# Windowed neighbour graph convolution, bidirectional row LSTM, normalised projection and residual

A Trainium2 kernel in raw Bass, and a series of changes to it. Each change is traced through the code, then its result is given.

Five engine programs run side by side and are ordered only by named semaphores. A first phase computes fc1 in 16 chunks; then 32 groups of eight 64-node windows pass through keys, top-k, one-hot gathers, GELU, maxima, fc2 and a residual sum, with each engine's `turn` working on several neighbouring groups at once and most tiles holding two slots. Activation's `copy_ab` and Pool's `split_ab` turn each group's edge products into three bf16 parts in `ab3`, which PE gathers with one-hot matmuls. The sums go to DRAM through `store_x1` and, as a high and a low part, into `xh_hi` and `xh_lo`, over which a 32-step scan runs from both ends of the rows. A projection, batch statistics, ReLU and a last addition of `x1r`, a view of `middle` placed over part of `xh_lo`, give the output.

## The inputs

The reference program's inputs, by name, type and shape:

~~~text
x: float32 [16, 48, 32, 32]
L0_conv_fc1_w: float32 [48, 48]
L0_conv_fc1_b: float32 [48]
L0_conv_fc1_s: float32 [48]
L0_conv_fc1_t: float32 [48]
L0_conv_ew: float32 [96, 96]
L0_conv_eb: float32 [96]
L0_conv_es: float32 [96]
L0_conv_et: float32 [96]
L0_conv_fc2_w: float32 [48, 96]
L0_conv_fc2_b: float32 [48]
L0_conv_fc2_s: float32 [48]
L0_conv_fc2_t: float32 [48]
L1_conv_w_f: float32 [192, 96, 3, 3]
L1_conv_b_f: float32 [192]
L1_conv_w_b: float32 [192, 96, 3, 3]
L1_conv_b_b: float32 [192]
L1_conv_w_proj: float32 [48, 96]
L1_conv_gamma: float32 [48]
L1_conv_beta: float32 [48]
~~~

## The kernel

This version passes the check below. Parts that the changes do not touch are left out, as marked.

~~~python
from contextlib import ExitStack
import concourse.bass as bass
from concourse import mybir
F32 = mybir.dt.float32
F32R = mybir.dt.float32r
U16 = mybir.dt.uint16
BF16 = mybir.dt.bfloat16
ALU = mybir.AluOpType
ACT = mybir.ActivationFunctionType
AX_X = mybir.AxisListType.X
P = 128
B, C, H, W = 16, 48, 32, 32
O = 2 * C
WS = 8
NODES = WS * WS
K = 9
PAIRS = B // 2
WROWS = H // WS
GROUPS = WROWS * PAIRS
WIN = 2 * (W // WS)
GN = WIN * NODES
HG = GN // 2
CHUNK = 512
CHUNKS = GROUPS * HG // CHUNK
HALF = 64
TOP = HALF + C
E9 = NODES * K
SLOT = (W + 1) * B + 2
TAPS = 3
BX = B // 2
NX = BX * W
EPS = 1e-5
LOWEST = -3.0e38
def split(t):
    return t.rearrange("p (h n) -> p h n", h=2)
def build(nc, xs, xrow, w1, ones_sel, col1, jcol, wedge, edge_scale, edge_shift, ident9, w2, col2,
          wl, wp, gb, comb, out):
    y_d = nc.dram_tensor("y_d", [2, C, 3, GROUPS * HG], F32, kind="Internal").ap()
    nr_d = nc.dram_tensor("nr_d", [3, CHUNKS, 2, 2, HG], F32, kind="Internal").ap()
    idx_d = nc.dram_tensor("idx_d", [GROUPS, WIN, NODES, K], U16, kind="Internal").ap()
    x1_d = nc.dram_tensor("x1_d", [H, C, B, W], F32, kind="Internal").ap()
    hist_d = nc.dram_tensor("hist_d", [H, 2, C, B, W], F32, kind="Internal").ap()
    with ExitStack() as ctx:
        def sem(name):
            return ctx.enter_context(nc.semaphore(name))
        def sb_in(stack):
            return lambda name, shape, dt: stack.enter_context(nc.sbuf_tensor(name, shape, dt))
        sb = sb_in(ctx)
        xh_hi = sb("xh_hi", [P, H, SLOT], F32R)
        with ExitStack() as sx:
            before_middle = sb_in(sx)("before_middle", [P, H // 4, SLOT], F32)
            middle = sb_in(sx)("middle", [P, H // 2, SLOT], F32)
        x1r = middle[:, :, 0:B * W]
        xh_lo = sb("xh_lo", [P, H, SLOT], F32R)
        with ExitStack() as s01:
# ... lines 56 to 108 left out
            wl_lo = a("wl_lo", [P, 2, 2, TAPS, TOP], F32R)
            ti = a("ti", [P, 2, NX], F32)
            tf = a("tf", [P, 2, NX], F32)
            tg = a("tg", [P, 2, NX], F32)
            to = a("to", [P, 2, NX], F32)
            cu = a("cu", [P, 2, NX], F32)
            cv = a("cv", [P, 2, NX], F32)
            c2 = a("c2", [P, 2, NX], F32)
            tc = a("tc", [P, 2, NX], F32)
            hp = a("hp", [O, 2, 2, B * W], F32)
            y_sb = a("y_sb", [P, H // 2, B * W], F32)
        pz = ctx.enter_context(nc.psum_tensor("pz", [P, 4, 512], F32))
        ps = [ctx.enter_context(nc.psum_tensor(f"ps{i}", [P, 512], F32)) for i in range(4)]
        p_fc1 = (ps[0], ps[1], ps[3])
        p_nrm = ps[2]
        p_keys = ps[0]
        p_ab = ps[1:3]
        p_fc2 = ps[3]
        p_comb = ps[2]
        names = """consts0 consts1 x_in0 x_in1 x_in2 t1_ready fc1_done y_ready y_sq_ready nrm_done
            y_hi_ready y_split y_stored0 y_stored1 y_stored2 nrm_ready norm_parts nrows_ready nrows_stored
            zeros_set pads_set own_loaded edge_parts edge_w own_set
            y_loaded0 y_loaded1 x_loaded0 x_loaded1 xres_loaded0 xres_loaded1 xn_ready keys_done
            topk_parts topk_done idx_stored0 idx_stored1 idx_here0 idx_here1 onehots ab_mm ab_copied
            ab_part ab_rest ab_split z_done gelus maxed fc2_done z2_ready x1_sum x1_hi x1_split
            x1_stored0 x1_stored1 sp_passed pool_passed dve_passed
            wl_loaded wl_scaled wl_split scan_init gates tanh_if tanh_go cells cell_parts tanh_c
            h2_ready h_hi h_lo hist0 hist1 consts2 wp_ready hp_loaded0 hp_loaded1 y_mm y_kept y_stats
            fold comb_mm stat x1r_pads x1r_loaded relus summed outs""".split()
        S = {n: sem(n) for n in names}
        block = ctx.enter_context(nc.Block())
        def reg(v, lo, n):
            return slice(v + lo, v + lo + n) if isinstance(v, int) else bass.ds(v + lo, n)
        def later(v, n=1):
            return not isinstance(v, int) or v >= n
        def nth(j, b, k):
            return j * 2 + (b + k), (b + k) % 2, j + (b + k) // 2
        def exists(g):
            return not isinstance(g, int) or 0 <= g < GROUPS
        def turns(engine, turn):
            for b in range(2):
                turn(0, b)
            with engine.Fori(1, GROUPS // 2 - 2) as j:
                for b in range(2):
                    turn(j, b)
            for j in (GROUPS // 2 - 2, GROUPS // 2 - 1):
                for b in range(2):
                    turn(j, b)
        def passed(engine, name):
            engine.sem_inc(S[name], 1)
        def one_row(t, i):
            return t[:, reg(i, 0, 1)].rearrange("p o n -> p (o n)")
        def chunks(engine, chunk):
            def three(j):
                for k in (1, 2, 3):
                    chunk(j * 3 + k, k % 3, j + k // 3)
            chunk(0, 0, 0)
            three(0)
            with engine.Fori(1, CHUNKS // 3 - 1) as j:
                three(j)
            three(CHUNKS // 3 - 1)
        def slots(t, g):
            wr, p = g // PAIRS, g % PAIRS
            return t[HALF:TOP, reg(wr * WS, 0, WS), 0:(W + 1) * B] \
                .rearrange("c r (h n) -> c h r n", h=2)[:, :, :, reg(p * (W + 1), 1, W)]
        def by_row(t):
            return t.rearrange("c (h r w) -> c h r w", h=2, w=W)
        def h_rows(t, row, x):
            at = (W + 1) * BX * x + 1
            return t[0:C, reg(row, 0, 1), at:at + (W + 1) * BX] \
                .rearrange("p o (b w) -> p (o b) w", w=W + 1)[:, :, 0:W]
        @block.sync
        def _(sp):
# ... lines 182 to 196 left out
            def store_y(c, b, n):
                sp.wait_ge(S["y_split"], c + 1)
                for h in range(2):
                    sp.dma_start(y_d[h, :, :, reg(c * CHUNK, 0, CHUNK)],
                                 y3[HALF * h:HALF * h + C, b].bitcast(F32)).then_inc(S[f"y_stored{b}"], 16)
# ... lines 202 to 206 left out
            sp.wait_ge(S["pads_set"], 4)
            def load_y(g, b, n):
                if later(g, 2):
                    sp.wait_ge(S["ab_mm"], g * 2 - 2)
                for form, at in ((1, 0), (2, HALF)):
                    sp.dma_start(split(y_hl[at:at + C, b].bitcast(F32)),
                                 y_d[:, :, form, reg(g * HG, 0, HG)].rearrange("h c n -> c h n")) \
                        .then_inc(S[f"y_loaded{b}"], 16)
            def load_whole(g, b):
                sp.dma_start(split(xl[0:C, b]), y_d[:, :, 0, reg(g * HG, 0, HG)].rearrange("h c n -> c h n")) \
                    .then_inc(S[f"x_loaded{b}"], 16)
            def load_norms(b, n):
                for q, dst in ((0, side[0:C, b]), (1, xl[HALF:HALF + 1, b]), (2, xr[HALF:HALF + 1, b])):
                    src = nr_d[q, reg(n, 0, 1), :, b]
                    if q == 0:
                        src = src.to_broadcast([C, 2, HG])
                    sp.dma_start(split(dst), src).then_inc(S[f"x_loaded{b}"], 16)
            def load_x(g, b, n):
                sp.wait_ge(S["keys_done"], g - 1)
                load_whole(g, b)
                load_norms(b, n)
            def load_xres(g, b, n):
                sp.dma_start(side[HALF:TOP, b], xrow[:, reg(g, 0, 1)].rearrange("c o n -> c (o n)")) \
                    .then_inc(S[f"xres_loaded{b}"], 16)
            def pass_idx(g, b, n):
                sp.wait_ge(S["topk_done"], g + 1)
                sp.dma_start(idx_d[reg(g, 0, 1)].rearrange("o (t s) n k -> (o s n) t k", s=2),
                             idx[:, b, :, 0:K]).then_inc(S[f"idx_stored{b}"], 16)
                sp.wait_ge(S[f"idx_stored{b}"], n * 16 + 16)
                sp.dma_start(ib[HALF * b:HALF * b + HALF],
                             idx_d[reg(g, 0, 1)].rearrange("o w n k -> o w (n k)")
                             .to_broadcast([HALF, WIN, E9])).then_inc(S[f"idx_here{b}"], 16)
            def store_x1(g, b, n):
                sp.wait_ge(S["x1_sum"], g + 1)
                wr = g // PAIRS
                p = g % PAIRS
                for h in range(2):
                    dst = x1_d[reg(wr * WS, 0, WS), :, reg(p, h * PAIRS, 1)]
                    sp.dma_start(dst.rearrange("r c o w -> c (r o) w"),
                                 x1[HALF:TOP, b].rearrange("c (h r w) -> c h r w", h=2, w=W)[:, h]) \
                        .then_inc(S[f"x1_stored{b}"], 16)
            for g in range(2):
                load_whole(g, g)
                load_y(g, g, 0)
            sp.wait_ge(S["nrows_ready"], 3)
            for q in range(3):
                sp.dma_start(nr_d[q].rearrange("c h g n -> (c h) (g n)"), nrows[:, q]) \
                    .then_inc(S["nrows_stored"], 16)
            sp.wait_ge(S["nrows_stored"], 48)
            for g in range(2):
                load_norms(g, 0)
            load_xres(0, 0, 0)
            pass_idx(0, 0, 0)
            load_x(2, 0, 1)
            load_y(2, 0, 1)
            pass_idx(1, 1, 0)
            load_x(3, 1, 1)
            def load_scan_weights():
                sp.wait_ge(S["ab_mm"], 2 * GROUPS)
                sp.wait_ge(S["keys_done"], GROUPS)
                sp.dma_start(wl_raw[:], wl).then_inc(S["wl_loaded"], 16)
            def turn(j, b):
                if isinstance(j, int) and nth(j, b, 0)[0] == GROUPS - 1:
                    load_scan_weights()
                for k, stage in ((4, load_x), (3, load_y), (2, pass_idx), (-1, store_x1), (1, load_xres)):
                    if exists(nth(j, b, k)[0]):
                        stage(*nth(j, b, k))
            turns(sp, turn)
            store_x1(GROUPS - 1, 1, GROUPS // 2 - 1)
            for b in range(2):
                sp.wait_ge(S[f"x1_stored{b}"], 32 * (GROUPS // 2))
            sp.dma_start(wp_sb[:], wp).then_inc(S["consts2"], 16)
            sp.dma_start(gb_sb[:], gb).then_inc(S["consts2"], 16)
            sp.dma_start(comb_sb[:], comb).then_inc(S["consts2"], 16)
            def store_h(s, x):
                sp.wait_ge(S["h2_ready"], s * 4 + (2 * x + 2))
                for d, row in ((0, s), (1, s * -1 + (H - 1))):
                    dst = hist_d[reg(row, 0, 1), d, :, BX * x:BX * x + BX].rearrange("o c b w -> (o c) (b w)")
                    sp.dma_start(dst, h2[:, x, d]).then_inc(S[f"hist{x}"], 16)
            def load_h(s, b):
                for x in range(2):
                    sp.wait_ge(S[f"hist{x}"], s * 32 + 32)
                    passed(sp, "sp_passed")
                if later(s, H // 2 + 2):
                    sp.wait_ge(S["y_mm"], s - (H // 2 + 1))
                for q, row in ((0, s), (1, s * -1 + (H - 1))):
                    sp.dma_start(hp[:, b, q], hist_d[reg(row, 0, 1)].rearrange("o d c b w -> (o d c) (b w)")) \
                        .then_inc(S[f"hp_loaded{b}"], 16)
            def step(s, b):
                for x in range(2):
                    store_h(s, x)
                if later(s, H // 2 + 1):
                    load_h(s - 1, 1 - b)
            step(0, 0)
            with sp.Fori(0, H // 4) as j:
                for b in range(2):
                    for x in range(2):
                        store_h(j * 2 + (1 + b), x)
            step(17, 1)
            with sp.Fori(0, H // 4 - 2) as j:
                for b in range(2):
                    step(j * 2 + (18 + b), b)
            sp.wait_ge(S["x1r_pads"], 1)
            sp.dma_start(x1r[0:C], x1_d[H // 2:H].rearrange("r c b w -> c r (b w)")).then_inc(S["x1r_loaded"], 16)
            with sp.Fori(0, H // 2) as i:
                sp.dma_start(x1r[HALF:TOP, reg(i, 0, 1)],
                             x1_d[reg(i * -1, H // 2 - 1, 1)].rearrange("r c b w -> c r (b w)")) \
                    .then_inc(S["x1r_loaded"], 16)
            step(30, 0)
            step(31, 1)
            load_h(31, 1)
            def store_out(i):
                sp.wait_ge(S["summed"], i + 1)
                for q, row in ((0, i + H // 2), (1, i * -1 + (H // 2 - 1))):
                    sp.dma_start(out[reg(row, 0, 1)].rearrange("o c b w -> (o c) (b w)"),
                                 one_row(y_sb, i)[HALF * q:HALF * q + C]).then_inc(S["outs"], 16)
            with sp.Fori(0, H // 2) as i:
                store_out(i)
            sp.wait_ge(S["outs"], 32 * H // 2)
        @block.tensor
        def _(pe):
            pe.wait_ge(S["consts0"], 48)
            def norms(c, b, first=False, last=False):
                pe.wait_ge(S["y_sq_ready"], c + 1)
                pe.matmul(p_nrm[0:2 * CHUNKS, :], sel_sb[:, c], y_sq[:, b], start=first, stop=last) \
                    .then_inc(S["nrm_done"], 1)
            def chunk(c, b, n):
                if c in (1, 3):
                    pe.wait_ge(S[f"x_in{1 + c // 3}"], 16)
                if later(n):
                    pe.wait_ge(S["y_sq_ready"], c - 2)
                pe.matmul(p_fc1[b][:, :], w1_sb[0:TOP, :], one_row(x_in, c)[0:TOP], start=True, stop=True) \
                    .then_inc(S["fc1_done"], 1)
                if later(c):
                    norms(c - 1, (b - 1) % 3, first=(c == 1))
            pe.wait_ge(S["x_in0"], 16)
            for c in range(CHUNKS):
                chunk(c, c % 3, c // 3)
            norms(CHUNKS - 1, (CHUNKS - 1) % 3, last=True)
            pe.wait_ge(S["edge_w"], 2)
            pe.wait_ge(S["nrm_ready"], 1)
            def keys(g, b, n):
                pe.wait_ge(S["xn_ready"], g + 1)
                if later(g):
                    pe.wait_ge(S["topk_parts"], g * 3 - 1)
                for w in range(WIN):
                    lo, at = NODES * w, NODES * (w // 2)
                    mm = pe.matmul(p_keys[HALF * (w % 2):HALF * (w % 2) + HALF, at:at + NODES],
                                   xl[0:HALF + 1, b, lo:lo + NODES], xr[0:HALF + 1, b, lo:lo + NODES],
                                   start=True, stop=True)
                mm.then_inc(S["keys_done"], 1)
            def edges(g, b, n):
                pe.wait_ge(S[f"y_loaded{b}"], n * 32 + 32)
                for k in range(2):
                    if later(g):
                        pe.wait_ge(S["ab_copied"], g * 2 + (k - 1))
                    for q in range(2):
                        at = 2 * NODES * (2 * k + q)
                        lhs = y_hl[:, b, at:at + 2 * NODES]
                        o = p_ab[k][:, 2 * O * q:2 * O * q + 2 * O]
                        pe.matmul(o, lhs, we_hi[:].rearrange("p a o -> p (a o)"), start=True, stop=False)
                        mm = pe.matmul(o, lhs, we_lo[:].rearrange("p a o -> p (a o)"), start=False, stop=True)
                    mm.then_inc(S["ab_mm"], 1)
            def gather(g, q, b):
                if q == 0:
                    pe.wait_ge(S["ab_split"], g + 1)
                pe.wait_ge(S["onehots"], g * 4 + (q + 1))
                for s in range(2):
                    w = 2 * q + s
                    if q > 0 or later(g):
                        pe.wait_ge(S["gelus"], g * 8 + (w - 1))
                    for h in range(2):
                        o = pz[0:O, 2 * s + h, 0:E9 // 2]
                        rhs = onehot[:, q % 2, s, h * (E9 // 2):(h + 1) * (E9 // 2)]
                        for part in range(3):
                            mm = pe.matmul(o, ab3[:, part, b, w], rhs, start=(part == 0), stop=(part == 2))
                    mm.then_inc(S["z_done"], 1)
            def fc2(g, b, n):
                pe.wait_ge(S["maxed"], g * 4 + 4)
                if later(g):
                    pe.wait_ge(S["z2_ready"], g)
                pe.matmul(p_fc2[HALF:TOP, :], w2_sb[:, :], hmax[:, b], start=True, stop=True) \
                    .then_inc(S["fc2_done"], 1)
            def turn(j, b):
                def gathers(*which):
                    for k, q in which:
                        g, buf, _ = nth(j, b, k)
                        if exists(g):
                            gather(g, q, buf)
                gathers((0, 2))
                if exists(nth(j, b, -1)[0]):
                    fc2(*nth(j, b, -1))
                gathers((0, 3))
                for k, stage in ((2, edges), (3, keys)):
                    if exists(nth(j, b, k)[0]):
                        stage(*nth(j, b, k))
                gathers((1, 0), (1, 1))
            keys(0, 0, 0)
            edges(0, 0, 0)
            keys(1, 1, 0)
            keys(2, 0, 1)
            edges(1, 1, 0)
            for q in range(2):
                gather(0, q, 0)
            turns(pe, turn)
            fc2(GROUPS - 1, 1, GROUPS // 2 - 1)
            pe.wait_ge(S["x1_split"], GROUPS)
            pe.wait_ge(S["wl_split"], 2)
            def gates(s, x):
                for m in range(2):
                    if later(s):
                        pe.wait_ge(S["tanh_go" if m else "tanh_if"], s * 8 + (4 * x - 4))
                    for d in range(2):
                        if m == 0 and later(s):
                            pe.wait_ge(S["h_hi"], s * 4 + (2 * x + d - 3))
                        row = s if d == 0 else s * -1 + (H - 1)
                        o = pz[0:TOP, 2 * x + m, NX * d:NX * d + NX]
                        n = 0
                        for src, wgt in ((xh_hi, wl_hi), (xh_hi, wl_lo), (xh_lo, wl_hi)):
                            if n == 6 and m == 0 and later(s):
                                pe.wait_ge(S["h_lo"], s * 4 + (2 * x + d - 3))
                            for t in range(TAPS):
# ... lines 429 to 432 left out
                                n += 1
                    mm.then_inc(S["gates"], 1)
            def project(i, b, n):
                pe.wait_ge(S[f"hp_loaded{b}"], n * 32 + 32)
                if later(i, 2):
                    pe.wait_ge(S["y_kept"], i - 1)
                for q in range(2):
                    mm = pe.matmul(ps[b][HALF * q:HALF * q + HALF, :], wp_sb[:, :], hp[:, b, q],
                                   start=True, stop=True)
                mm.then_inc(S["y_mm"], 1)
            def step(s, b):
                for x in range(2):
                    gates(s, x)
                if later(s, H // 2 + 2):
                    project(s - (H // 2 + 2), b, (s - (H // 2 + 2)) // 2)
            step(0, 0)
            with pe.Fori(0, H // 4) as j:
                for b in range(2):
                    for x in range(2):
                        gates(j * 2 + (1 + b), x)
            step(17, 1)
            pe.wait_ge(S["wp_ready"], 1)
            step(18, 0)
            step(19, 1)
            with pe.Fori(1, H // 4 - 2) as j:
                for b in range(2):
                    for x in range(2):
                        gates(j * 2 + (18 + b), x)
                    project(j * 2 + b, b, j)
            step(30, 0)
            step(31, 1)
            project(14, 0, 7)
            project(15, 1, 7)
            pe.wait_ge(S["fold"], 1)
            for q in range(2):
                mm = pe.matmul(p_comb[:, 4 * q:4 * q + 2], comb_sb[:, q], mv[:, :], start=True, stop=True)
            mm.then_inc(S["comb_mm"], 1)
        @block.scalar
        def _(act):
            act.wait_ge(S["t1_ready"], 2)
            def chunk(c, b, n):
                act.wait_ge(S["fc1_done"], c + 1)
                if later(n):
                    act.wait_ge(S[f"y_stored{b}"], n * 32)
                    act.wait_ge(S["nrm_done"], c - 2)
                act.activation(y3[:, b, 0].bitcast(F32), p_fc1[b][:, :], ACT.Identity, bias=t1[:, 1:2],
                               scale=col1_sb[:, 1:2]).then_inc(S["y_ready"], 1)
                act.activation(y_sq[:, b], p_fc1[b][:, :], ACT.Square, bias=t1[:, 1:2],
                               scale=col1_sb[:, 1:2]).then_inc(S["y_sq_ready"], 1)
# ... lines 482 to 485 left out
            act.wait_ge(S["nrows_stored"], 48)
            def copy_ab(g, b):
                for k in range(2):
                    act.wait_ge(S["ab_mm"], g * 2 + (k + 1))
                    if k == 0 and later(g):
                        act.wait_ge(S["ab_split"], g)
                    bank = p_ab[k][:, 0:4 * O].rearrange("p (q a o) -> p q a o", q=2, a=2)
                    to_windows = ab[:, 4 * k:4 * k + 4].rearrange("p (q s) o -> p q s o", s=2)
                    for s in range(2):
                        rows = slice(HALF * s, HALF * s + HALF)
                        act.activation(to_windows[0:HALF, :, s], bank[rows, :, 1], ACT.Copy)
                        ins = act.activation(to_windows[HALF:P, :, s], bank[rows, :, 0], ACT.Copy)
                    ins.then_inc(S["ab_copied"], 1)
                act.wait_ge(S["ab_copied"], g * 2 + 2)
                if later(g, 2):
                    act.wait_ge(S["z_done"], g * 8 - 8)
                act.activation(ab3[:, 0, b], ab[:], ACT.Copy).then_inc(S["ab_part"], 1)
            def gelu(g, q):
                for s in range(2):
                    act.wait_ge(S["z_done"], g * 8 + (2 * q + s + 1))
                    if q >= 2 or later(g):
                        act.wait_ge(S["maxed"], g * 4 + (q - 1))
                    act.activation(gel[:, q % 2, s].rearrange("p (h n) -> p h n", h=2),
                                   pz[0:O, 2 * s:2 * s + 2, 0:E9 // 2], ACT.Gelu).then_inc(S["gelus"], 1)
            def fc2_out(g):
                act.wait_ge(S["fc2_done"], g + 1)
                if later(g):
                    act.wait_ge(S["x1_sum"], g)
                act.activation(z2[HALF:TOP], p_fc2[HALF:TOP, :], ACT.Identity, bias=t2[HALF:TOP, 1:2],
                               scale=col2_sb[HALF:TOP, 1:2]).then_inc(S["z2_ready"], 1)
            def x1_high(g, b):
                act.wait_ge(S["x1_sum"], g + 1)
                act.activation(slots(xh_hi, g), by_row(x1[HALF:TOP, b]), ACT.Copy).then_inc(S["x1_hi"], 1)
            def turn(j, b):
                (g, _, _), next_, last = nth(j, b, 0), nth(j, b, 1), nth(j, b, -1)
                gelu(g, 1)
                gelu(g, 2)
                if exists(last[0]):
                    fc2_out(last[0])
                if exists(g - 2):
                    x1_high(*nth(j, b, -2)[0:2])
                gelu(g, 3)
                if exists(g + 2):
                    copy_ab(*nth(j, b, 2)[0:2])
                if exists(next_[0]):
                    gelu(next_[0], 0)
            act.wait_ge(S["own_set"], 4)
            act.wait_ge(S["zeros_set"], 4)
            copy_ab(0, 0)
            gelu(0, 0)
            copy_ab(1, 1)
            turns(act, turn)
            fc2_out(GROUPS - 1)
            x1_high(GROUPS - 2, 0)
            x1_high(GROUPS - 1, 1)
            act.wait_ge(S["scan_init"], 4)
            def tanh_gate(s, x, m, d, dst, at):
                act.activation(dst[HALF * d:HALF * d + C, x],
                               pz[at:at + C, 2 * x + m, NX * d:NX * d + NX], ACT.Tanh) \
                    .then_inc(S["tanh_go" if m else "tanh_if"], 1)
            def gate_i(s, x):
                act.wait_ge(S["gates"], s * 4 + (2 * x + 1))
                if later(s):
                    act.wait_ge(S["cell_parts"], s * 2 + (x - 1))
                for d in range(2):
                    tanh_gate(s, x, 0, d, ti, 0)
            def gate_f(s, x):
                for d in range(2):
                    tanh_gate(s, x, 0, d, tf, HALF)
            def gates_g_o(s, x):
                act.wait_ge(S["gates"], s * 4 + (2 * x + 2))
                if later(s):
                    act.wait_ge(S["h2_ready"], s * 4 + (2 * x - 2))
                for d in range(2):
                    tanh_gate(s, x, 1, d, tg, 0)
                for d in range(2):
                    tanh_gate(s, x, 1, d, to, HALF)
            def keep(i, b):
                act.wait_ge(S["y_mm"], i + 1)
                act.activation(one_row(y_sb, i), ps[b][:, :], ACT.Copy).then_inc(S["y_kept"], 1)
            def step(s, b, projects=False):
                for x in range(2):
                    gates_g_o(s, x)
                    act.wait_ge(S["cells"], s * 2 + (x + 1))
                    act.activation(tc[0:TOP, x], c2[0:TOP, x], ACT.Tanh, scale=0.5).then_inc(S["tanh_c"], 1)
                    more = x == 0 or not (isinstance(s, int) and s == H - 1)
                    following = (s, 1) if x == 0 else (s + 1, 0)
                    if more:
                        gate_i(*following)
                    for d, row in ((0, s + 1), (1, s * -1 + (H - 2))):
                        if isinstance(s, int) and s == H - 1:
                            break
                        act.wait_ge(S["h2_ready"], s * 4 + (2 * x + d + 1))
                        act.activation(h_rows(xh_hi, row, x), h2[:, x, d].rearrange("p (b w) -> p b w", w=W),
                                       ACT.Copy).then_inc(S["h_hi"], 1)
                    if more:
                        gate_f(*following)
                    if x == 0 and projects:
                        keep(s - (H // 2 + 3), 1 - b)
# ... lines 585 to 598 left out
            for i in range(13, H // 2):
                keep(i, i % 2)
            act.wait_ge(S["stat"], 3)
            act.activation(st[:, 3:4], st[:, 2:3], ACT.Sqrt).then_inc(S["stat"], 1)
            act.wait_ge(S["stat"], 8)
            with act.Fori(0, H // 2) as i:
                act.activation(one_row(y_sb, i), one_row(y_sb, i), ACT.Relu, bias=st[:, 7:8],
                               scale=st[:, 5:6]).then_inc(S["relus"], 1)
        @block.gpsimd
        def _(pool):
            for t in (xh_hi, xh_lo):
                pool.memset(t[:].bitcast(F32), 0.0).then_inc(S["zeros_set"], 1)
            pool.wait_ge(S["zeros_set"], 2)
            pool.memset(xh_hi[32:HALF].bitcast(F32), 1.0).then_inc(S["zeros_set"], 1)
            pool.wait_ge(S["zeros_set"], 3)
            pool.memset(xh_hi[32:C].bitcast(F32), 0.0).then_inc(S["zeros_set"], 1)
            pool.wait_ge(S["fc1_done"], CHUNKS)
            pool.memset(y_hl[32:HALF].bitcast(F32), 0.0).then_inc(S["pads_set"], 1)
            pool.memset(y_hl[96:P].bitcast(F32), 1.0).then_inc(S["pads_set"], 1)
            pool.memset(xl[32:HALF], 0.0).then_inc(S["pads_set"], 1)
            pool.memset(xr[32:HALF], 0.0).then_inc(S["pads_set"], 1)
            pool.wait_ge(S["pads_set"], 4)
            pool.wait_ge(S["zeros_set"], 4)
            def unit(g, b, n):
                pool.wait_ge(S[f"x_loaded{b}"], n * 64 + 64)
                pool.tensor_tensor(xr[0:C, b], xl[0:C, b], side[0:C, b], ALU.mult) \
                    .then_inc(S["xn_ready"], 1)
            def split_ab(g, b, n):
                if later(g, 3):
                    pool.wait_ge(S["x1_sum"], g - 2)
                pool.wait_ge(S["ab_part"], g + 1)
                pool.tensor_tensor(ab[:], ab[:], ab3[:, 0, b], ALU.subtract).then_inc(S["ab_rest"], 1)
                pool.wait_ge(S["ab_rest"], g * 2 + 1)
                passed(pool, "pool_passed")
                pool.tensor_scalar(ab3[:, 1, b], ab[:], 1.0, 0.0, ALU.mult, ALU.add).then_inc(S["ab_rest"], 1)
                pool.wait_ge(S["ab_rest"], g * 2 + 2)
                pool.tensor_tensor(ab3[:, 2, b], ab[:], ab3[:, 1, b], ALU.subtract).then_inc(S["ab_split"], 1)
            def residual(g, b, n):
                if isinstance(g, int) and g < 2:
                    pool.wait_ge(S["ab_split"], g + 3)
                pool.wait_ge(S["z2_ready"], g + 1)
                pool.wait_ge(S[f"xres_loaded{b}"], n * 16 + 16)
                if later(n):
                    pool.wait_ge(S[f"x1_stored{b}"], n * 32)
                pool.tensor_tensor(x1[HALF:TOP, b], z2[HALF:TOP], side[HALF:TOP, b], ALU.add) \
                    .then_inc(S["x1_sum"], 1)
            def x1_low(g, b, n):
                if exists(g + 3):
                    pool.wait_ge(S["ab_split"], g + 4)
                pool.wait_ge(S["x1_hi"], g + 1)
                pool.tensor_tensor(slots(xh_lo, g), by_row(x1[HALF:TOP, b]), slots(xh_hi, g).bitcast(F32),
                                   ALU.subtract).then_inc(S["x1_split"], 1)
            def turn(j, b):
                for k, stage in ((3, unit), (-2, x1_low), (-1, residual), (2, split_ab)):
                    if exists(nth(j, b, k)[0]):
                        stage(*nth(j, b, k))
            for g in range(2):
                unit(g, g, 0)
            split_ab(0, 0, 0)
            unit(2, 0, 1)
            split_ab(1, 1, 0)
            turns(pool, turn)
            x1_low(GROUPS - 2, 0, GROUPS // 2 - 1)
            residual(GROUPS - 1, 1, GROUPS // 2 - 1)
            x1_low(GROUPS - 1, 1, GROUPS // 2 - 1)
            pool.wait_ge(S["gates"], 4 * (3 * H // 4 + 1))
            pool.memset(x1r[32:HALF], 0.0).then_inc(S["x1r_pads"], 1)
        @block.vector
        def _(dve):
            dve.wait_ge(S["consts0"], 48)
            dve.tensor_tensor(t1[:, 0:1], col1_sb[:, 0:1], col1_sb[:, 1:2], ALU.mult).then_inc(S["t1_ready"], 1)
            dve.wait_ge(S["t1_ready"], 1)
            dve.tensor_tensor(t1[:, 1:2], t1[:, 0:1], col1_sb[:, 2:3], ALU.add).then_inc(S["t1_ready"], 1)
            def chunk(c, b, n):
                dve.wait_ge(S["y_ready"], c + 1)
                dve.tensor_copy(y3[:, b, 1], y3[:, b, 0].bitcast(F32)).then_inc(S["y_hi_ready"], 1)
                dve.wait_ge(S["y_hi_ready"], c + 1)
                dve.tensor_tensor(y3[:, b, 2], y3[:, b, 0].bitcast(F32), y3[:, b, 1].bitcast(F32), ALU.subtract) \
                    .then_inc(S["y_split"], 1)
            chunks(dve, chunk)
            dve.wait_ge(S["consts1"], 6 * 16)
            EP = S["edge_parts"]
            dve.tensor_tensor(we[:, 0], we_raw[:, 0], we_raw[:, 1], ALU.subtract).then_inc(EP, 1)
            dve.tensor_tensor(we[:, 1], we_raw[:, 1], we_mul[:], ALU.mult).then_inc(EP, 1)
            dve.tensor_tensor(t2[HALF:TOP, 0:1], col2_sb[HALF:TOP, 0:1], col2_sb[HALF:TOP, 1:2], ALU.mult) \
                .then_inc(EP, 1)
            dve.wait_ge(EP, 3)
            dve.tensor_tensor(we[:, 0], we[:, 0], we_mul[:], ALU.mult).then_inc(EP, 1)
            dve.tensor_tensor(t2[HALF:TOP, 1:2], t2[HALF:TOP, 0:1], col2_sb[HALF:TOP, 2:3], ALU.add) \
                .then_inc(EP, 1)
            dve.wait_ge(EP, 5)
            dve.tensor_tensor(we[:], we[:], we_add[:], ALU.add).then_inc(EP, 1)
            dve.wait_ge(EP, 6)
            dve.tensor_copy(we_hi[:], we[:]).then_inc(S["edge_w"], 1)
            dve.wait_ge(S["edge_w"], 1)
# ... lines 694 to 705 left out
            TP = S["topk_parts"]
# ... lines 707 to 728 left out
            def one_hot(g, b, n, q):
                if q == 0:
                    dve.wait_ge(S[f"idx_here{b}"], n * 16 + 16)
                if q >= 2 or later(g):
                    dve.wait_ge(S["z_done"], g * 8 + (2 * q - 2))
                at = HALF * b
                dve.tensor_scalar(onehot[0:HALF, q % 2], ib[at:at + HALF, 2 * q:2 * q + 2],
                                  jcol_sb[at:at + HALF, 0:1], None, ALU.is_equal).then_inc(S["onehots"], 1)
            def maxima(g, b, n, q):
                dve.wait_ge(S["gelus"], g * 8 + (2 * q + 2))
                if q == 0 and later(g, 2):
                    dve.wait_ge(S["fc2_done"], g - 1)
                at = HG * (q // 2) + 2 * WS * (q % 2)
                dst = hmax[:, b, HG * (q // 2):HG * (q // 2) + HG] \
                    .rearrange("p (r w c) -> p w r c", r=WS, c=WS)[:, 2 * (q % 2):2 * (q % 2) + 2]
                dve.tensor_reduce(dst, gel[:, q % 2].rearrange("p w (r c k) -> p w r c k", r=WS, k=K),
                                  AX_X, ALU.max).then_inc(S["maxed"], 1)
            def turn(j, b):
                now, next_ = nth(j, b, 0), nth(j, b, 1)
                def find(part):
                    if exists(nth(j, b, 2)[0]):
                        topk(*nth(j, b, 2), part)
                find(0)
                one_hot(*now, 2)
                maxima(*now, 0)
                find(1)
                one_hot(*now, 3)
                maxima(*now, 1)
                find(2)
                maxima(*now, 2)
                find(3)
                if exists(next_[0]):
                    one_hot(*next_, 0)
                maxima(*now, 3)
                if exists(next_[0]):
                    one_hot(*next_, 1)
            for g in range(2):
                for part in range(4):
# ... lines 767 to 783 left out
            for b in range(2):
                dve.wait_ge(S[f"x1_stored{b}"], 32 * (GROUPS // 2))
            dve.wait_ge(S["x1_split"], GROUPS)
            for t in (ti, tf, tg, c2):
                dve.memset(t[:], 0.0).then_inc(S["scan_init"], 1)
            dve.wait_ge(S["scan_init"], 4)
            def cell(s, x, last=False):
                dve.wait_ge(S["tanh_if"], s * 8 + (4 * x + 4))
                if later(s):
# ... lines 793 to 803 left out
                for d in range(2):
                    at = HALF * d
                    dve.scalar_tensor_tensor(h2[:, x, d], to[at:at + C, x], 1.0, tc[at:at + C, x],
                                             ALU.add, ALU.mult).then_inc(S["h2_ready"], 1)
                if last:
                    return
                for d, row in ((0, s + 1), (1, s * -1 + (H - 2))):
# ... lines 811 to 813 left out
            def stats(i):
                dve.wait_ge(S["y_kept"], i + 1)
                dve.bn_stats(one_row(bst, i), one_row(y_sb, i)).then_inc(S["y_stats"], 1)
            def step(s, projects=False):
                for x in range(2):
                    cell(s, x, last=isinstance(s, int) and s == H - 1)
                    if x == 1 and projects:
                        stats(s - (H // 2 + 3))
# ... lines 822 to 837 left out
            dve.wait_ge(S["y_stats"], H // 2)
            dve.bn_aggr(mv[:, :], bst[:].rearrange("p r n -> p (r n)")).then_inc(S["fold"], 1)
            dve.wait_ge(S["comb_mm"], 1)
            ST = S["stat"]
            dve.tensor_copy(st[:, 0:1], p_comb[:, 4:5]).then_inc(ST, 1)
# ... lines 843 to 854 left out
            dve.tensor_tensor(st[:, 7:8], gb_sb[:, 1:2], st[:, 6:7], ALU.subtract).then_inc(ST, 1)
            dve.wait_ge(S["x1r_loaded"], 16 * (H // 2 + 1))
            with dve.Fori(0, H // 2) as i:
                dve.wait_ge(S["relus"], i + 1)
                dve.tensor_tensor(one_row(y_sb, i)[0:TOP], one_row(y_sb, i)[0:TOP], one_row(x1r, i)[0:TOP],
                                  ALU.add).then_inc(S["summed"], 1)
def kernel(**inputs):
    import numpy as np
# ... lines 863 to 866 left out
    def halves(cols):
        t = z((P, cols.shape[1]), np.float32)
        t[0:C] = t[HALF:TOP] = cols
        return t
# ... lines 871 to 873 left out
    xs[0:C], xs[HALF:TOP] = by_window[0], by_window[1]
    xrow = x.transpose(2, 3, 1, 0, 4, 5, 6).reshape(C, GROUPS, GN)
    w1 = z((P, P), np.float32)
    w1[0:C, 0:C] = w1[HALF:TOP, HALF:TOP] = f["L0_conv_fc1_w"].T
# ... lines 878 to 914 left out
    aps = {k: nc.dram_tensor(k, v.shape, F32, kind="ExternalInput").ap()
           for k, v in arrays.items()}
    out = nc.dram_tensor("out", (H, C, B, W), F32, kind="ExternalOutput").ap()
# ... lines 918 to 921 left out
~~~

## The check

Each version is built for the chip and then run in the instruction-level simulator with its race detector on. The run must end, and the outputs must be finite and agree with the reference within bounds. A version can fail by a data race (a PSUM bank conflict among them), a semaphore race, a deadlock, NaN or inf, wrong values, a read of memory that it has not written, or a refusal by the build. The simulator fills memory that was never written with NaN and refuses most reads of bytes that still belong to an earlier tile.

## Change 1, to the kernel above

~~~diff
--- before.py
+++ after.py
@@ -268,7 +268,7 @@
             def turn(j, b):
                 if isinstance(j, int) and nth(j, b, 0)[0] == GROUPS - 1:
                     load_scan_weights()
-                for k, stage in ((4, load_x), (3, load_y), (2, pass_idx), (-1, store_x1), (1, load_xres)):
+                for k, stage in ((3, load_y), (2, pass_idx), (4, load_x), (-1, store_x1), (1, load_xres)):
                     if exists(nth(j, b, k)[0]):
                         stage(*nth(j, b, k))
             turns(sp, turn)
@@ -393,10 +393,9 @@
                         g, buf, _ = nth(j, b, k)
                         if exists(g):
                             gather(g, q, buf)
-                gathers((0, 2))
                 if exists(nth(j, b, -1)[0]):
                     fc2(*nth(j, b, -1))
-                gathers((0, 3))
+                gathers((0, 2), (0, 3))
                 for k, stage in ((2, edges), (3, keys)):
                     if exists(nth(j, b, k)[0]):
                         stage(*nth(j, b, k))
@@ -518,25 +517,23 @@
                 act.activation(slots(xh_hi, g), by_row(x1[HALF:TOP, b]), ACT.Copy).then_inc(S["x1_hi"], 1)
             def turn(j, b):
                 (g, _, _), next_, last = nth(j, b, 0), nth(j, b, 1), nth(j, b, -1)
+                if exists(next_[0]):
+                    copy_ab(*next_[0:2])
                 gelu(g, 1)
                 gelu(g, 2)
                 if exists(last[0]):
                     fc2_out(last[0])
-                if exists(g - 2):
-                    x1_high(*nth(j, b, -2)[0:2])
                 gelu(g, 3)
-                if exists(g + 2):
-                    copy_ab(*nth(j, b, 2)[0:2])
+                if exists(last[0]):
+                    x1_high(*last[0:2])
                 if exists(next_[0]):
                     gelu(next_[0], 0)
             act.wait_ge(S["own_set"], 4)
             act.wait_ge(S["zeros_set"], 4)
             copy_ab(0, 0)
             gelu(0, 0)
-            copy_ab(1, 1)
             turns(act, turn)
             fc2_out(GROUPS - 1)
-            x1_high(GROUPS - 2, 0)
             x1_high(GROUPS - 1, 1)
             act.wait_ge(S["scan_init"], 4)
             def tanh_gate(s, x, m, d, dst, at):
@@ -649,14 +646,13 @@
                 pool.tensor_tensor(slots(xh_lo, g), by_row(x1[HALF:TOP, b]), slots(xh_hi, g).bitcast(F32),
                                    ALU.subtract).then_inc(S["x1_split"], 1)
             def turn(j, b):
-                for k, stage in ((3, unit), (-2, x1_low), (-1, residual), (2, split_ab)):
+                for k, stage in ((3, unit), (1, split_ab), (-2, x1_low), (-1, residual)):
                     if exists(nth(j, b, k)[0]):
                         stage(*nth(j, b, k))
             for g in range(2):
                 unit(g, g, 0)
             split_ab(0, 0, 0)
             unit(2, 0, 1)
-            split_ab(1, 1, 0)
             turns(pool, turn)
             x1_low(GROUPS - 2, 0, GROUPS // 2 - 1)
             residual(GROUPS - 1, 1, GROUPS // 2 - 1)
~~~

The change reorders the stages in the SP, PE, Activation and Pool turns, running copy_ab and split_ab one group ahead instead of two and x1_high one group behind. Two things are to be checked: whether the waits of copy_ab, split_ab and gather on ab_mm, ab_part, ab_split and z_done form no cycle, and whether residual, now last in Pool's turn, can raise x1_sum while x1_high waits for it.

The prologues run `copy_ab(0, 0)` and `split_ab(0, 0, 0)`; turn g then handles group g + 1 on both engines, so groups 1 to 31 follow once each. `copy_ab` of g + 1 awaits `ab_mm` up to 2g + 4 and, from group 2, `z_done` 8g. PE raises both before turn g: edges of g + 1 follow the gathers of g - 1. Its `ab_split` wait, g + 1, is met by Pool's preceding `split_ab`. It then raises `ab_part` to g + 2, `split_ab` raises `ab_split` to g + 2, and the q = 0 gather of g + 1, near the end of PE's turn g, awaits that count. The chain runs one way, and those waits also guard `ab` and the two `ab3` slots. The moves on PE and SP rest on earlier turns as well: fc2 of g - 1 awaits `maxed` 4g and `z2_ready` g - 1, both from turn g - 1, and `load_x` of g + 4 feeds `unit` one Pool turn later.

In Pool's turn g, `split_ab` awaits `x1_sum` g - 1 from the turn before. `x1_low` of g - 2 awaits `ab_split` g + 2, raised just ahead of it, and `x1_hi` g - 1 from Activation's turn g - 1. `residual` of g - 1 awaits `z2_ready` g, from `fc2_out`, which Activation issues ahead of `x1_high`. So `x1_sum` reaches g while `x1_high` waits.

Verdict: it passes the check.

Result: the version passed the check.

## Change 2, on top of change 1

~~~diff
--- before.py
+++ after.py
@@ -393,9 +393,10 @@
                         g, buf, _ = nth(j, b, k)
                         if exists(g):
                             gather(g, q, buf)
+                gathers((0, 2))
                 if exists(nth(j, b, -1)[0]):
                     fc2(*nth(j, b, -1))
-                gathers((0, 2), (0, 3))
+                gathers((0, 3))
                 for k, stage in ((2, edges), (3, keys)):
                     if exists(nth(j, b, k)[0]):
                         stage(*nth(j, b, k))
~~~

On the PE queue, the change issues the q = 2 gather of the current group before fc2 of the previous group instead of after it. Two things are to be checked: whether that gather's waits on onehots and gelus can be met before fc2 is issued, and whether fc2 still runs early enough for fc2_out, which Activation places between gelu(g, 2) and gelu(g, 3), and for maxima's fc2_done wait.

The q = 2 gather of group g awaits `onehots` 4g + 3 and `gelus` 8g + 3 and 8g + 4. The first count comes from `one_hot(*now, 2)`, whose `z_done` wait of 8g + 2 is met by the q = 0 gather in PE's turn g - 1. The other two come from `gelu(g, 1)`, which awaits `z_done` 8g + 4 from the q = 1 gather of that same PE turn and `maxed` 4g from the previous group's maxima. Ahead of it in its turn Activation runs only `copy_ab` of g + 1, whose `ab_split` g + 1 belongs to Pool's preceding turn and whose `ab_mm` and `z_done` counts belong to PE's preceding turn. Each supplier lies ahead of fc2 of g - 1.

fc2 of g - 1 awaits `maxed` 4g and, from group 1, `z2_ready` g - 1, both from turn g - 1. PE now issues gather 2, fc2, gather 3; Activation consumes them as `gelu(g, 2)`, `fc2_out`, `gelu(g, 3)`, in the same order. `maxima(*now, 0)`, which `gelu(g, 2)` needs through `maxed` 4g + 1, awaits `fc2_done` g - 1. That is fc2 of g - 2, issued one PE turn earlier, so the slot of `hmax` is free.

Verdict: it passes the check.

Result: the version passed the check.

## Change 3, on top of change 1

~~~diff
--- before.py
+++ after.py
@@ -646,7 +646,7 @@
                 pool.tensor_tensor(slots(xh_lo, g), by_row(x1[HALF:TOP, b]), slots(xh_hi, g).bitcast(F32),
                                    ALU.subtract).then_inc(S["x1_split"], 1)
             def turn(j, b):
-                for k, stage in ((3, unit), (1, split_ab), (-2, x1_low), (-1, residual)):
+                for k, stage in ((3, unit), (-2, x1_low), (-1, residual), (2, split_ab)):
                     if exists(nth(j, b, k)[0]):
                         stage(*nth(j, b, k))
             for g in range(2):
~~~

In Pool's turn, the change moves split_ab from second place to last and runs it for the group two ahead instead of one ahead. Two things are to be checked: whether prologue and turns together call split_ab once for every group, in order, and whether ab_part reaches the count split_ab awaits when Activation's copy_ab runs one group ahead and itself waits on ab_split.

The Pool prologue calls `split_ab(0, 0, 0)`, and turn (0, 0) now passes `nth(0, 0, 2)`, group 2, to `split_ab`. Turn (0, 1) passes group 3. Group 1 gets no call, so after the prologue `ab_split` is 1 and its next increment has to come from group 2.

That call awaits `ab_part` 3. Activation's `copy_ab(0, 0)` and the `copy_ab` of group 1 at the head of turn 0 raise it to 2; the third increment belongs to `copy_ab` of group 2, at the head of turn 1. Before it, turn 0 ends with `gelu(next_[0], 0)` for group 1, which awaits `z_done` 9. Group 0's gathers give 8, and the ninth comes from the q = 0 gather of group 1. PE holds that gather at `ab_split` 2. So Activation waits for PE, PE for Pool, and Pool for Activation.

A second fault stands behind the first: `copy_ab` of group 2 itself needs `ab_split` 2, which only the held Pool call could raise. Activation meets the GELU wait first because it is issued one turn earlier.

Verdict: it deadlocks.

Result: the version deadlocked.

~~~text
DeadlockException: Deadlock detected!
simulate(): machine quiescent with 8 timeline(s) still parked — deadlock:
  Core 0: ACT waits for PE, PE waits for PL, PL waits for ACT.
  The program has branches, so an instruction said to be still to come may never run.
  Core 0: ACT is stuck at I-3057 (EventSemaphore, just before kernel.py:507): z_done (Sem145) is 8 and must be >= 9. PE I-949 (Matmult, kernel.py:382) would add 1, but comes 6 instructions after I-943, where PE is stuck; 55 more instructions would add to it.
  Core 0: PE is stuck at I-943 (EventSemaphore, just before kernel.py:382): ab_split (Sem144) is 1 and must be >= 2. PL I-4158 (TensorTensor, kernel.py:632) would add 1, but comes 3 instructions after I-4153, where PL is stuck; 5 more instructions would add to it.
[cut]
~~~
